# A change to a kernel

A Trainium2 kernel in Tile for eight cores. Each change is traced through the code before it is run; then its result is given, and at the end why.

## The inputs

From the reference program:

~~~python
kernel_name = 'mk_prb_d1_jaxref_r4_b32457'
~~~

The reference program's inputs, by name, type and shape, before any split over the cores:

~~~text
L0_attn_x: bfloat16 [4, 1024, 256]
L0_attn_Wq: bfloat16 [256, 256]
L0_attn_Wk: bfloat16 [256, 64]
L0_attn_Wv: bfloat16 [256, 64]
L0_attn_Wo: bfloat16 [256, 256]
L0_ffn_router_weight: bfloat16 [16, 256]
L0_ffn_router_bias: bfloat16 [16]
L0_ffn_w_gate: bfloat16 [16, 128, 256]
L0_ffn_w_up: bfloat16 [16, 128, 256]
L0_ffn_w_down: bfloat16 [16, 256, 128]
~~~

## The kernel

This version passes the check below.

~~~python
import concourse.bass as bass
import concourse.tile as tile
from concourse import mybir
from concourse.libnrt import (
    PhysicalAddress,
    get_dma_mask_from_physical,
    logical_to_physical_core_id,
)
BF = mybir.dt.bfloat16
F32 = mybir.dt.float32
ACTF = mybir.ActivationFunctionType
ALU = mybir.AluOpType
ENG = mybir.EngineType
AX = mybir.AxisListType
N_RANKS = 8
NJ = 4
NG = 4
NE = 16
def input_shard_spec():
    every = ("core_a", "core_b", "hbm")
    return {
        "L0_attn_x": (("core_a", "core_b"), "hbm", None),
        "L0_ffn_w_gate": (every, None, None),
        "L0_ffn_w_up": (every, None, None),
        "L0_ffn_w_down": (every, None, None),
    }
def _phys(arm, rank):
    first = arm.logical - arm.logical % N_RANKS
    return logical_to_physical_core_id(first + rank, arm.node_id_4 & 1, trn_type="TRN2")
def _send(tcc, arm, to_rank, sem, pairs):
    me, to = arm.pa.phys, _phys(arm, to_rank)
    mask = get_dma_mask_from_physical(me, to)
    pa = PhysicalAddress.from_phys(to)
    engines = [e for e in range(16) if mask >> e & 1]
    per = len(engines) // len(pairs)
    transfers = []
    for k, (src, dst) in enumerate(pairs):
        m = sum(1 << e for e in engines[k * per:(k + 1) * per])
        transfers.append(
            bass.RemoteDMATransfer(
                dma_engine_mask=m,
                srcs=[src],
                dsts=[bass.Dst(dst, rid=pa.rid, pnc=pa.pnc, write_sem=sem.sem)],
                alu_op=bass.HOSTGEN_ALU_COPY,
            )
        )
    tcc.remote_dma_fused(transfers)
def _n_engines(arm, frm, to):
    return bin(get_dma_mask_from_physical(_phys(arm, frm), _phys(arm, to))).count("1")
def kernel(tc, ins, outs):
    nc = tc.nc
    v, act, pe, pool, sp = nc.vector, nc.scalar, nc.tensor, nc.gpsimd, nc.sync
    out = outs[0]
    x_in = ins["L0_attn_x"]
    with (
        tc.manual_schedule(),
        tc.sbuf_pool(name="const", bufs=1) as cp,
        tc.sbuf_pool(name="work", bufs=2) as wp,
        tc.sbuf_pool(name="prob", bufs=26) as prp,
        tc.psum_pool(name="ps_s", bufs=3) as ps_s,
        tc.psum_pool(name="ps_a", bufs=1) as ps_a,
        tc.psum_pool(name="ps_b", bufs=1) as ps_b,
        tc.tile_pool(name="dram", bufs=1, space=bass.MemoryType.DRAM) as dp,
    ):
        x_sb = cp.tile([128, NJ, 256], BF, name="x_sb")
        kvx = cp.tile([128, 2560], BF, name="kvx")
        kvo = cp.tile([128, 2560], BF, name="kvo")
        gath = cp.tile([128, NJ, N_RANKS, 256], BF, name="gath")
        x_v = x_in[0].rearrange("(p j) h -> p j h", j=NJ)
        wk_sb = cp.tile([128, 2, 64], BF, name="wk_sb")
        wv_sb = cp.tile([128, 2, 64], BF, name="wv_sb")
        wq_sb = cp.tile([128, 2, 256], BF, name="wq_sb")
        wg_n = cp.tile([128, 2, 256], BF, name="wg_n")
        wu_n = cp.tile([128, 2, 256], BF, name="wu_n")
        wd_n = cp.tile([128, 2, 2, 128], BF, name="wd_n")
        rw_sb = cp.tile([NE, 256], BF, name="rw_sb")
        bias_b = cp.tile([128, NE], BF, name="bias_b")
        sp.dma_start(out=x_sb[:, 0:2], in_=x_v[:, 0:2])
        act.dma_start(out=x_sb[:, 2:4], in_=x_v[:, 2:4])
        sp.dma_start(out=wk_sb[:], in_=ins["L0_attn_Wk"].rearrange("(c p) n -> p c n", p=128))
        sp.dma_start(out=wq_sb[:], in_=ins["L0_attn_Wq"].rearrange("(c p) n -> p c n", p=128))
        sp.dma_start(out=rw_sb[:], in_=ins["L0_ffn_router_weight"][:, :])
        sp.dma_start(out=wg_n[:], in_=ins["L0_ffn_w_gate"].rearrange("e i h -> i e h"))
        sp.dma_start(out=wu_n[:], in_=ins["L0_ffn_w_up"].rearrange("e i h -> i e h"))
        for e in range(2):
            sp.dma_start(out=wd_n[:, e], in_=ins["L0_ffn_w_down"][e].rearrange("(c p) i -> p c i", p=128))
        sp.dma_start(out=wv_sb[:], in_=ins["L0_attn_Wv"].rearrange("(c p) n -> p c n", p=128))
        sp.dma_start(out=bias_b[:], in_=ins["L0_ffn_router_bias"][:].partition_broadcast(128))
        warm = cp.tile([128, 512], BF, name="warm")
        v.memset(warm[:], 0.0)
        tick = cp.tile([128, 1], F32, name="tick")
        eps = cp.tile([128, 1], F32, name="eps")
        v.memset(eps[:], 1e-5)
        act.activation(tick[:], eps[:], ACTF.Sqrt)
        ident = cp.tile([128, 128], BF, name="ident")
        pool.memset(ident[:], 0.0)
        pool.affine_select(out=ident[:], in_=ident[:], compare_op=ALU.not_equal, fill=1.0,
                           base=0, pattern=[[-1, 128]], channel_multiplier=1)
        wk_p = cp.tile([128, 2, NG, 4, 32], BF, name="wk_p")
        wq_p = cp.tile([128, 2, NG, 4, 32], BF, name="wq_p")
        v.memset(wk_p[:], 0.0)
        v.memset(wq_p[:], 0.0)
        wgu_o = cp.tile([128, 2, 4, 128], BF, name="wgu_o")
        wd_o = cp.tile([128, 2, 2, 128], BF, name="wd_o")
        wgu_a = cp.tile([128, N_RANKS, 2, 4, 128], BF, name="wgu_a")
        wd_a = cp.tile([128, N_RANKS, 2, 2, 128], BF, name="wd_a")
        xT = cp.tile([128, 2, 512], BF, name="xT")
        rwT = cp.tile([128, 2, NE], BF, name="rwT")
        comb = cp.tile([128, NJ, NE], BF, name="comb")
        combT = cp.tile([NE, 512], BF, name="combT")
        cb = cp.tile([128, NE, 512], BF, name="cb")
        scr = dp.tile([NE, 512], BF, name="scr")
        wt = ps_s.tile([128, 2, 8, 128], BF, name="wt", tag="s")
        px = ps_s.tile([128, 2, 2, 512], BF, name="px", tag="s")
        wmp = ps_s.tile([128, 2, 512], F32, name="wmp", tag="s")
        def keep_warm(n):
            for i in range(n):
                pe.matmul(wmp[:, 0, :], lhsT=warm[:, 0:128], rhs=warm[:], start=True, stop=True)
        keep_warm(7)
        for j in range(NJ):
            if j == 2:
                for c in range(2):
                    pe.transpose(px[:, 1, c, 0:NE], rw_sb[:, 128 * c:128 * c + 128], ident[0:NE, 0:NE])
            for c in range(2):
                pe.transpose(px[:, 0, c, 128 * j:128 * j + 128], x_sb[:, j, 128 * c:128 * c + 128], ident[:])
        for e in range(2):
            for c in range(2):
                pe.transpose(wt[:, 0, 4 * e + c, :], wg_n[:, e, 128 * c:128 * c + 128], ident[:])
            for c in range(2):
                pe.transpose(wt[:, 0, 4 * e + 2 + c, :], wu_n[:, e, 128 * c:128 * c + 128], ident[:])
        for e in range(2):
            for c in range(2):
                pe.transpose(wt[:, 1, 2 * e + c, :], wd_n[:, e, c, :], ident[:])
        for g in range(NG):
            pool.tensor_copy(
                wk_p[:, :, g, :, 0:16],
                wk_sb[:, :, 16 * g:16 * g + 16].unsqueeze(2).to_broadcast([128, 2, 4, 16]))
            pool.tensor_copy(
                wq_p[:, :, g, :, 0:16], wq_sb[:, :, 64 * g:64 * g + 64].rearrange("p c (h d) -> p c h d", d=16))
            if g == 0:
                st = cp.tile([128, NJ, 6], F32, name="st")
                mv = cp.tile([128, NJ, 2], F32, name="mv")
                std = cp.tile([128, NJ], F32, name="std")
                rstd = cp.tile([128, NJ], F32, name="rstd")
                xn = cp.tile([128, NJ, 256], BF, name="xn")
                for jj in (0, 2):
                    for j in (jj, jj + 1):
                        v.bn_stats(st[:, j, :], x_sb[:, j, :])
                    for j in (jj, jj + 1):
                        v.bn_aggr(mv[:, j, :], st[:, j, :])
                act.activation(std[:], mv[:, :, 1], ACTF.Sqrt, bias=eps[:, 0:1])
                v.tensor_copy(rwT[:], px[:, 1, :, 0:NE])
                v.reciprocal(rstd[:], std[:])
                act.activation(tick[:], eps[:], ACTF.Exp)
                for j in range(NJ):
                    v.tensor_scalar(
                        xn[:, j, :], x_sb[:, j, :], mv[:, j, 0:1], rstd[:, j:j + 1],
                        op0=ALU.subtract, op1=ALU.mult)
        v_own = kvo[:, 2048:].rearrange("p (j g d) -> p j g d", j=4, g=NG)
        pool.memset(kvo[:, 2048:], 1.0)
        ones = cp.tile([128, 128], BF, name="ones")
        pool.memset(ones[:], 1.0)
        sel = cp.tile([128, 4], BF, name="sel")
        pool.memset(sel[:], 0.0)
        pool.affine_select(out=sel[:], in_=sel[:], compare_op=ALU.not_equal, fill=1.0,
                           base=-16, pattern=[[-32, 4]], channel_multiplier=1)
        tri = cp.tile([128, 4, 4], F32, name="tri")
        pool.memset(tri[:], 1.0)
        pool.affine_select(out=tri[:], in_=tri[:], compare_op=ALU.is_gt, fill=0.0,
                           base=0, pattern=[[1, 4], [-1, 4]], channel_multiplier=0)
        wo_p = cp.tile([128, NG, 256], BF, name="wo_p")
        pool.memset(wo_p[:], 0.0)
        wo_v = ins["L0_attn_Wo"].rearrange("(g h d) n -> h d g n", g=NG, h=4)
        for h in range(4):
            sp.dma_start(out=wo_p[32 * h:32 * h + 16, :, :], in_=wo_v[h])
        xnT = cp.tile([128, 2, 512], BF, name="xnT")
        pts = [ps.tile([128, 512], BF, name="pt", tag="m") for ps in (ps_a, ps_b)]
        for j in range(NJ):
            for c in range(2):
                pe.transpose(pts[c][:, 128 * j:128 * j + 128], xn[:, j, 128 * c:128 * c + 128], ident[:])
        keep_warm(2)
        v.tensor_copy(xnT[:, 0], pts[0][:])
        v.tensor_copy(xnT[:, 1], pts[1][:])
        act.copy(xT[:], px[:, 0])
        v.tensor_copy(wgu_o[:].rearrange("p e b n -> p (e b) n"), wt[:, 0])
        v.tensor_copy(wd_o[:].rearrange("p e b n -> p (e b) n"), wt[:, 1, 0:4])
        qT = cp.tile([128, NG, 512], BF, name="qT")
        pq = {}
        def project(g):
            kp = ps_a.tile([128, 512], F32, name="kp", tag="m")
            qp = ps_b.tile([128, 512], F32, name="qp", tag="m")
            for w_p, o in ((wk_p, kp), (wq_p, qp)):
                for c in range(2):
                    pe.matmul(o[:], lhsT=w_p[:, c, g].rearrange("p h d -> p (h d)"), rhs=xnT[:, c, :],
                              start=c == 0, stop=c == 1)
            pq[g] = (kp, qp)
        def evac_k(g, eng=None):
            if eng is act:
                act.copy(kvo[:, 512 * g:512 * g + 512], pq[g][0][:])
            else:
                v.tensor_copy(kvo[:, 512 * g:512 * g + 512], pq[g][0][:])
        def evac_q(g, lo=0, hi=512):
            v.tensor_copy(qT[:, g, lo:hi], pq[g][1][:, lo:hi])
        def project_v():
            vp = ps_a.tile([128, 4, 64], F32, name="vp", tag="m")
            for j in range(NJ):
                for c in range(2):
                    pe.matmul(vp[:, j, :], lhsT=xnT[:, c, 128 * j:128 * j + 128], rhs=wv_sb[:, c, :],
                              start=c == 0, stop=c == 1)
            v.tensor_copy(v_own[:, :, :, 0:16], vp[:].rearrange("p j (g d) -> p j g d", g=NG))
        with tc.collective(replica_groups=[list(range(N_RANKS))], shared_outs=[kvx[:], gath[:], wgu_a[:], wd_a[:]], sems=3 + NJ) as tcc:
            def send_w(k):
                for dst, src in (((wgu_a, wgu_o), (wd_a, wd_o))[k],):
                    tcc.remote_dma_broadcast_einops(
                        dst[:].rearrange("p r e b n -> p r (e b n)"), src[:].rearrange("p e b n -> p (e b n)"),
                        remote_sem=tcc.sems[1 + NJ + k], repeat="R p f -> S p R f")
            def recv_w(k):
                tcc.wait_inc(tcc.sems[1 + NJ + k], 16, acquire=[(wgu_a, wd_a)[k][:]])
            def send_kv():
                for arm in tc.SwitchCoreId([ENG.Pool], n=256):
                    me = arm.logical % N_RANKS
                    _send(tcc, arm, me ^ 1, tcc.sems[0],
                          [(kvo[:], kvx[:])])
            def recv_kv():
                tcc.wait_inc(tcc.sems[0], 16, acquire=[kvx[:]])
            late = []
            sh = [128, NJ, NE]
            sh4 = [128, NJ, 4, 4]
            def f32t(name, shape):
                return cp.tile(shape, F32, name=name)
            cs, t1, t2, t3 = f32t("cs", [128, NE]), f32t("t1", sh), f32t("t2", sh), f32t("t3", sh)
            th, sc, s = f32t("th", sh), f32t("sc", sh), f32t("s", sh)
            pr, gs, c1, c2 = f32t("pr", [128, 16, 6]), f32t("gs", [128, NJ, 4]), f32t("c1", sh4), f32t("c2", sh4)
            bt, gm, pen = f32t("bt", [128, 16]), f32t("gm", [128, 16]), f32t("pen", [128, 16])
            mk, m8, rp = f32t("mk", [128, 16, 4]), f32t("m8", [128, NJ, 8]), f32t("rp", sh)
            pk, ws, wsum, wr = f32t("pk", sh), f32t("ws", sh), f32t("wsum", [128, NJ]), f32t("wr", [128, NJ])
            lp = wmp[:, 1, 0:(NJ + 1) * NE].rearrange("p (j e) -> p j e", e=NE)
            s4 = s[:].rearrange("p j (g k) -> p (j g) k", k=4)
            other = gs[:].unsqueeze(2).to_broadcast(sh4)
            this = gs[:].unsqueeze(3).to_broadcast(sh4)
            mkj = mk[:].rearrange("p j k -> p (j k)").rearrange("p (j e) -> p j e", e=NE)
            def logits():
                for j in range(NJ):
                    for c in range(2):
                        pe.matmul(lp[:, j, :], lhsT=xT[:, c, 128 * j:128 * j + 128], rhs=rwT[:, c, :],
                                  start=c == 0, stop=c == 1)
                for c in range(2):
                    pe.matmul(lp[:, NJ, :], lhsT=ones[:], rhs=rwT[:, c, :], start=c == 0, stop=c == 1)
            def tt(o, a, b, op):
                return lambda: v.tensor_tensor(o, a, b, op=op)
            def ts(o, a, x, y, op0, op1=None):
                if op1 is None:
                    return lambda: v.tensor_scalar(o, a, x, None, op0=op0)
                return lambda: v.tensor_scalar(o, a, x, y, op0=op0, op1=op1)
            def red(o, a, op):
                return lambda: v.tensor_reduce(o, a, axis=AX.X, op=op)
            chain_a = [
                lambda: v.tensor_copy(cs[:], lp[:, NJ, :]),
                tt(t1[:], cs[:].unsqueeze(1).to_broadcast(sh), mv[:, :, 0:1].to_broadcast(sh), ALU.mult),
                tt(t2[:], lp[:, 0:NJ, :], t1[:], ALU.subtract),
                tt(t3[:], t2[:], rstd[:].unsqueeze(2).to_broadcast(sh), ALU.mult),
            ]
            chain_b = [
                ts(sc[:], th[:], 0.5, 0.5, ALU.mult, ALU.add),
                tt(s[:], sc[:], bias_b[:].unsqueeze(1).to_broadcast(sh), ALU.add),
                tt(pr[:, :, 0:2], s4[:, :, 0:2], s4[:, :, 2:4], ALU.add),
                tt(pr[:, :, 2:4], s4[:, :, 0:4:2], s4[:, :, 1:4:2], ALU.add),
                tt(pr[:, :, 4:5], s4[:, :, 0:1], s4[:, :, 3:4], ALU.add),
                tt(pr[:, :, 5:6], s4[:, :, 1:2], s4[:, :, 2:3], ALU.add),
                red(gs[:].rearrange("p j g -> p (j g)"), pr[:], ALU.max),
                tt(c1[:], other, this, ALU.is_gt),
                tt(c2[:], other, this, ALU.is_equal),
                tt(c2[:], c2[:], tri[:].unsqueeze(1).to_broadcast(sh4), ALU.mult),
                tt(c1[:], c1[:], c2[:], ALU.add),
                red(bt[:], c1[:].rearrange("p j g k -> p (j g) k"), ALU.add),
                ts(gm[:], bt[:], 1.5, None, ALU.is_lt),
                ts(pen[:], gm[:], 1.0, 1e9, ALU.subtract, ALU.mult),
                tt(mk[:], s4, gm[:].unsqueeze(2).to_broadcast([128, 16, 4]), ALU.mult),
                tt(mk[:], mk[:], pen[:].unsqueeze(2).to_broadcast([128, 16, 4]), ALU.add),
            ]
            chain_b += [lambda j=j: v.max(m8[:, j, :], mkj[:, j, :]) for j in range(NJ)]
            chain_b += [lambda: v.tensor_copy(m8[:, :, 4:8], m8[:, :, 0:1].to_broadcast([128, NJ, 4]))]
            chain_b += [lambda j=j: v.match_replace(rp[:, j, :], m8[:, j, :], mkj[:, j, :], -3e38) for j in range(NJ)]
            chain_b += [
                ts(pk[:], rp[:], -1e38, None, ALU.is_lt),
                tt(ws[:], sc[:], pk[:], ALU.mult),
                red(wsum[:], ws[:], ALU.add),
                ts(wsum[:], wsum[:], 1e-20, 0.8, ALU.add, ALU.mult),
                lambda: v.reciprocal(wr[:], wsum[:]),
                tt(comb[:], ws[:], wr[:].unsqueeze(2).to_broadcast(sh), ALU.mult),
            ]
            def step(n):
                for _ in range(min(n, len(chain_b))):
                    chain_b.pop(0)()
            def router_c():
                p3 = ps_b.tile([NE, 512], BF, name="p3", tag="m")
                for j in range(NJ):
                    pe.transpose(p3[:, 128 * j:128 * j + 128], comb[:, j, :], ident[:])
                v.tensor_copy(combT[:], p3[:])
                sp.dma_start(out=scr[:], in_=combT[:])
                for q in range(4):
                    sp.dma_start(out=cb[:, 4 * q:4 * q + 4, :],
                                 in_=scr[4 * q:4 * q + 4, :].partition_broadcast(128))
            hT = cp.tile([128, NE, 512], BF, name="hT")
            plain = []
            def expert(e):
                up = ps_b.tile([128, 512], F32, name="up", tag="m")
                for c in range(2):
                    pe.matmul(up[:], lhsT=wgu_a[:, e // 2, e % 2, 2 + c, :], rhs=xnT[:, c, :], start=c == 0, stop=c == 1)
                gp = ps_a.tile([128, 512], F32, name="gp", tag="m")
                for c in range(2):
                    pe.matmul(gp[:], lhsT=wgu_a[:, e // 2, e % 2, c, :], rhs=xnT[:, c, :], start=c == 0, stop=c == 1)
                uc = wp.tile([128, 512], BF, name="uc", bufs=4)
                if e < 6:
                    v.tensor_copy(uc[:], up[:])
                    plain.append(e)
                else:
                    v.tensor_tensor(uc[:], up[:], cb[:, e, :], op=ALU.mult)
                def rest():
                    thx = wp.tile([128, 512], F32, name="thx")
                    act.activation(thx[:], gp[:], ACTF.Tanh, scale=0.5)
                    a1 = wp.tile([128, 512], BF, name="a1", bufs=4)
                    v.scalar_tensor_tensor(a1[:], thx[:], 1.0, gp[:], op0=ALU.add, op1=ALU.mult)
                    pool.tensor_tensor(hT[:, e, :], a1[:], uc[:], op=ALU.mult)
                late.append(rest)
            def combine(e):
                pool.tensor_tensor(hT[:, e, :], hT[:, e, :], cb[:, e, :], op=ALU.mult)
            on = cp.tile([128, NJ, NG, 128], BF, name="on")
            osb = cp.tile([128, NJ, NG, 128], BF, name="osb")
            probs = {}
            ots = {}
            def av(j, g, sides=(0, 1)):
                if sides[0] == 0:
                    ots[j, g] = ps_b.tile([128, 128], F32, name="ot", tag="m")
                ot = ots[j, g]
                for s in sides:
                    kv = kvo if s == 0 else kvx
                    vv = kv[:, 2048:].rearrange("p (j g d) -> p j g d", j=4, g=NG)
                    for c in range(4):
                        for h in range(4):
                            pe.matmul(ot[32 * h:32 * h + 32, :], lhsT=vv[:, c, g, :],
                                      rhs=probs[j, s, g][h // 2][:, h % 2, c, :],
                                      start=s == 0 and c == 0, stop=s == 1 and c == 3, skip_group_check=True)
                if sides[-1] == 1:
                    v.tensor_copy(osb[:, j, g, :], ot[:])
            rrs = {}
            def post_a(j, gs, ps=ps_b, tag="m"):
                sm = ps.tile([128, 16], F32, name="sm", tag=tag)
                for g in gs:
                    pe.matmul(sm[:, 4 * g:4 * g + 4], lhsT=osb[:, j, g, :], rhs=sel[:], start=True, stop=True)
                rr = wp.tile([128, 16], BF, name="rr")
                with nc.allow_low_precision("the normalizer is rounded as the probabilities are"):
                    v.reciprocal(rr[:, 4 * gs[0]:4 * gs[-1] + 4], sm[:, 4 * gs[0]:4 * gs[-1] + 4])
                rrs[j] = rr
            def post_b(j, gs, ps=ps_b, tag="m"):
                rr = rrs[j]
                rb = ps.tile([128, NG, 128], F32, name="rb", tag=tag)
                for g in gs:
                    for h in range(4):
                        pe.matmul(rb[32 * h:32 * h + 32, g, :],
                                  lhsT=rr[:, 4 * g + h:4 * g + h + 1].to_broadcast([128, 32]),
                                  rhs=ident[:], start=True, stop=True)
                sl = slice(gs[0], gs[-1] + 1)
                v.tensor_tensor(on[:, j, sl], osb[:, j, sl], rb[:, sl], op=ALU.mult)
            ys = {}
            def y_ffn(j, lo, hi):
                if lo == 0:
                    ys[j] = ps_a.tile([128, 256], F32, name="y", tag="m")
                for e in range(lo, hi):
                    pe.matmul(ys[j][:], lhsT=hT[:, e, 128 * j:128 * j + 128],
                              rhs=wd_a[:, e // 2, e % 2].rearrange("p c i -> p (c i)"), start=e == 0, stop=False)
            def y_attn(j, gs):
                for g in gs:
                    pe.matmul(ys[j][:], lhsT=on[:, j, g, :], rhs=wo_p[:, g, :], start=False, stop=g == NG - 1)
                if gs[-1] == NG - 1:
                    ob = wp.tile([128, 256], BF, name="ob")
                    v.tensor_tensor(ob[:], ys[j][:], x_sb[:, j, :], op=ALU.add)
                    ys[j] = ob
            def emit(j):
                ob = ys[j]
                for arm in tc.SwitchCoreId([ENG.Pool, ENG.SP], n=256):
                    me = arm.logical % N_RANKS
                    if me:
                        _send(tcc, arm, 0, tcc.sems[1 + j], [(ob[:], gath[:, j, me, :])])
                    else:
                        total = sum(_n_engines(arm, r, 0) for r in range(1, N_RANKS))
                        tcc.wait_inc(tcc.sems[1 + j], total, acquire=[gath[:, j]])
                        o_v = out.rearrange("b (s p j) h -> p (b s) j h", s=2, j=NJ)
                        sp.dma_start(out=o_v[:, 0, j, :], in_=ob[:])
                        sp.dma_start(out=o_v[:, 1:N_RANKS, j, :], in_=gath[:, j, 1:N_RANKS, :])
            pairs = [(0, 0, g) for g in range(NG)] + [(1, 0, g) for g in range(NG)]
            pairs += [(0, 1, g) for g in range(NG)] + [(1, 1, g) for g in range(NG)]
            pairs += [(j, s, g) for j in (2, 3) for g in range(NG) for s in range(2)]
            def scores(i):
                j, s, g = pairs[i]
                kv = kvo if s == 0 else kvx
                t = [ps_s.tile([128, 2, 4, 128], F32, name="sc_t", tag="s") for _ in range(2)]
                for c in range(4):
                    for h in range(4):
                        pe.matmul(t[h // 2][:, h % 2, c, :],
                                  lhsT=kv[32 * h:32 * h + 32, 512 * g + 128 * c:512 * g + 128 * c + 128],
                                  rhs=qT[32 * h:32 * h + 32, g, 128 * j:128 * j + 128],
                                  start=True, stop=True)
                return t
            avs = {}
            for g in range(NG):
                avs[9 + g] = (0, g)
                avs[13 + g] = (1, g)
                avs[18 + 2 * g] = (2, g)
                if g < 3:
                    avs[26 + 2 * g] = (3, g)
            ALL = (0, 1, 2, 3)
            units = []
            for j in range(NJ):
                first = 25 if j == 2 else 20
                if j < 3:
                    units.append((first, 0.2, post_a, (j, ALL)))
                for q in range(4):
                    units.append((20, 0.53, y_ffn, (j, 4 * q, 4 * q + 4)))
                    if q == 1 and j < 3:
                        units.append((20, 0.4, post_b, (j, ALL)))
                if j < 3:
                    units.append((20, 0.53, y_attn, (j, ALL)))
                    units.append((20, 0.0, emit, (j,)))
            logits()
            project(0)
            evac_k(0, act)
            for f in chain_a[:3]:
                f()
            evac_q(0, 0, 128)
            cur = scores(0)
            chain_a[3]()
            evac_q(0, 128, 512)
            project(1)
            evac_k(1)
            evac_q(1, 0, 128)
            send_w(0)
            credit = 0.0
            units_j = [0, 1, 2]
            for i in range(32):
                if i < 31:
                    if i == 6:
                        recv_kv()
                    if i in avs:
                        av(*avs[i])
                    nxt = scores(i + 1)
                probs[pairs[i]] = []
                for k in range(2):
                    p = prp.tile([128, 2, 4, 128], BF, name="pr_t")
                    act.activation(p[:].rearrange("p a b c -> p (a b c)"),
                                   cur[k][:].rearrange("p a b c -> p (a b c)"), ACTF.Exp, scale=0.25)
                    probs[pairs[i]].append(p)
                    if i == 0 and k == 0:
                        act.activation(th[:], t3[:], ACTF.Tanh, scale=0.5)
                cur = nxt
                for f in late:
                    f()
                late.clear()
                if i == 0:
                    evac_q(1, 128, 512)
                    project(2)
                    step(2)
                    evac_k(2)
                    step(2)
                    evac_q(2)
                    step(2)
                    project(3)
                    evac_k(3)
                    step(2)
                    evac_q(3)
                    step(3)
                elif i == 1:
                    project_v()
                    send_kv()
                    step(2)
                    step(99)
                    send_w(1)
                elif i == 3:
                    router_c()
                    recv_w(0)
                if 4 <= i < 20:
                    expert(i - 4)
                if i >= 9 and plain:
                    combine(plain.pop(0))
                if i == 19:
                    recv_w(1)
                if i >= 20:
                    credit = min(credit, 0.5) + 1.45 - (0.63 if i in avs else 0.0)
                    if units and units[0][2] is emit:
                        units.pop(0)[2](units_j.pop(0))
                    while units and credit > 0 and units[0][0] <= i:
                        _, cost, f, a = units.pop(0)
                        f(*a)
                        credit -= cost
                        if f is y_attn:
                            break
            for _, _, f, a in units:
                f(*a)
            post_a(3, (0, 1, 2), ps_s, "s")
            post_b(3, (0, 1, 2), ps_s, "s")
            y_attn(3, (0, 1, 2))
            av(3, 3)
            post_a(3, (3,))
            post_b(3, (3,))
            y_attn(3, (3,))
            emit(3)
~~~

## The check

Each version is built for the chip and then run in the instruction-level simulator with its race detector on. The run must end, and the outputs must be finite and agree with the reference within bounds. A version can fail by a data race, a semaphore race, a deadlock, NaN or inf, wrong values, a read of memory that it has not written, or a refusal by the build. The simulator fills memory that was never written with NaN and refuses most reads of bytes that still belong to an earlier tile. Tile gives a tile its slot at its first write; tiles of one tag take their slots in the order in which the code first writes them, while other ready work may be reordered; a deadlock over slots is found when the kernel is built.

## Change 1, to the kernel above

~~~diff
--- before.py
+++ after.py
@@ -156,6 +156,15 @@
                     v.tensor_scalar(
                         xn[:, j, :], x_sb[:, j, :], mv[:, j, 0:1], rstd[:, j:j + 1],
                         op0=ALU.subtract, op1=ALU.mult)
+        selq = cp.tile([128, NG, 16], BF, name="selq")
+        pool.memset(selq[:], 0.0)
+        for h in range(4):
+            pool.memset(selq[32 * h:32 * h + 32].rearrange("p g m -> p (g m)")[:, h:64:20], 1.0)
+        k2m = cp.tile([16, 1], F32, name="k2m")
+        k2x = cp.tile([16, 1], F32, name="k2x")
+        q2m = cp.tile([16, 1], F32, name="q2m")
+        big = cp.tile([32, 32], F32, name="big")
+        pool.memset(big[:], 0.0)
         v_own = kvo[:, 2048:].rearrange("p (j g d) -> p j g d", j=4, g=NG)
         pool.memset(kvo[:, 2048:], 1.0)
         ones = cp.tile([128, 128], BF, name="ones")
@@ -208,7 +217,7 @@
                     pe.matmul(vp[:, j, :], lhsT=xnT[:, c, 128 * j:128 * j + 128], rhs=wv_sb[:, c, :],
                               start=c == 0, stop=c == 1)
             v.tensor_copy(v_own[:, :, :, 0:16], vp[:].rearrange("p j (g d) -> p j g d", g=NG))
-        with tc.collective(replica_groups=[list(range(N_RANKS))], shared_outs=[kvx[:], gath[:], wgu_a[:], wd_a[:]], sems=3 + NJ) as tcc:
+        with tc.collective(replica_groups=[list(range(N_RANKS))], shared_outs=[kvx[:], gath[:], wgu_a[:], wd_a[:], k2x[:]], sems=4 + NJ) as tcc:
             def send_w(k):
                 for dst, src in (((wgu_a, wgu_o), (wd_a, wd_o))[k],):
                     tcc.remote_dma_broadcast_einops(
@@ -221,6 +230,70 @@
                     me = arm.logical % N_RANKS
                     _send(tcc, arm, me ^ 1, tcc.sems[0],
                           [(kvo[:], kvx[:])])
+            sq = cp.tile([128, NG, 512], BF, name="sq")
+            def squares(src, g):
+                pool.tensor_tensor(sq[:, g], src, src, op=ALU.mult)
+            def norms(o, ps):
+                n2 = ps.tile([16, 512], F32, name="n2", tag="m")
+                for g in range(NG):
+                    pe.matmul(n2[:], lhsT=selq[:, g], rhs=sq[:, g], start=g == 0, stop=g == NG - 1)
+                v.tensor_reduce(o[:], n2[:], axis=AX.X, op=ALU.max)
+            def send_k2():
+                for arm in tc.SwitchCoreId([ENG.Pool], n=256):
+                    me = arm.logical % N_RANKS
+                    _send(tcc, arm, me ^ 1, tcc.sems[3 + NJ], [(k2m[:], k2x[:])])
+            def recv_k2():
+                tcc.wait_inc(tcc.sems[3 + NJ], 16, acquire=[k2x[:]])
+            def flag():
+                km = cp.tile([16, 1], F32, name="km")
+                v.tensor_tensor(km[:], k2m[:], k2x[:], op=ALU.max)
+                v.tensor_tensor(big[0:16, 0:1], q2m[:], km[:], op=ALU.mult)
+                bigT = cp.tile([32, 32], F32, name="bigT")
+                v.transpose(bigT[:], big[:])
+                bm = cp.tile([1, 1], F32, name="bm")
+                v.tensor_reduce(bm[:], bigT[0:1, :], axis=AX.X, op=ALU.max)
+                fl = cp.tile([1, 1], mybir.dt.int32, name="fl")
+                v.tensor_scalar(fl[:], bm[:], 16.0 * 3600.0, None, op0=ALU.is_gt)
+                return nc.values_load(fl[0:1, 0:1], engines=[ENG.PE, ENG.Activation, ENG.DVE],
+                                      min_val=0, max_val=1)
+            def with_row_max(done, ahead, ahead_t):
+                onec = cp.tile([128, 1], F32, name="onec")
+                v.tensor_reduce(onec[:], sel[:], axis=AX.X, op=ALU.add)
+                mxs = cp.tile([128, 2, NJ * NG * 4], F32, name="mxs")
+                for j in range(NJ):
+                    for g in range(NG):
+                        for h in range(4):
+                            for s_, (kv, ps) in enumerate(((kvo, ps_a), (kvx, ps_b))):
+                                t = ps.tile([128, 512], F32, name="qk", tag="m")
+                                pe.matmul(t[:], lhsT=qT[32 * h:32 * h + 32, g, 128 * j:128 * j + 128],
+                                          rhs=kv[32 * h:32 * h + 32, 512 * g:512 * g + 512], start=True, stop=True)
+                                n = (j * NG + g) * 4 + h
+                                v.tensor_reduce(mxs[:, s_, n:n + 1], t[:], axis=AX.X, op=ALU.max)
+                mneg = cp.tile([128, NJ * NG, 128], BF, name="mneg")
+                v.memset(mneg[:], 0.0)
+                v.tensor_tensor(mxs[:, 0], mxs[:, 0], mxs[:, 1], op=ALU.max)
+                v.tensor_scalar(mneg[:, :, 16:128:32], mxs[:, 0].rearrange("p (a h) -> p a h", h=4), -1.0, None,
+                                op0=ALU.mult)
+                for j in range(NJ):
+                    for g in range(NG):
+                        t = ps_a.tile([128, 128], BF, name="mt", tag="m")
+                        pe.transpose(t[:], mneg[:, j * NG + g, :], ident[:])
+                        qs = qT[:, g, 128 * j:128 * j + 128]
+                        v.tensor_tensor(qs, qs, t[:], op=ALU.add)
+                for kv in (kvo, kvx):
+                    v.tensor_scalar(kv[:, 0:2048], kv[:, 0:2048], onec[:, 0:1], None, op0=ALU.add)
+                for i in range(done):
+                    j, s_, g = pairs[i]
+                    kv = kvo if s_ == 0 else kvx
+                    for h in range(4):
+                        t = (ps_a, ps_b)[h % 2].tile([128, 4, 128], F32, name="sr", tag="m")
+                        for c in range(4):
+                            pe.matmul(t[:, c, :],
+                                      lhsT=kv[32 * h:32 * h + 32, 512 * g + 128 * c:512 * g + 128 * c + 128],
+                                      rhs=qT[32 * h:32 * h + 32, g, 128 * j:128 * j + 128], start=True, stop=True)
+                        act.activation(probs[pairs[i]][h // 2][:, h % 2].rearrange("p c q -> p (c q)"),
+                                       t[:].rearrange("p c q -> p (c q)"), ACTF.Exp, scale=0.25)
+                scores(ahead, ahead_t)
             def recv_kv():
                 tcc.wait_inc(tcc.sems[0], 16, acquire=[kvx[:]])
             late = []
@@ -391,10 +464,11 @@
             pairs = [(0, 0, g) for g in range(NG)] + [(1, 0, g) for g in range(NG)]
             pairs += [(0, 1, g) for g in range(NG)] + [(1, 1, g) for g in range(NG)]
             pairs += [(j, s, g) for j in (2, 3) for g in range(NG) for s in range(2)]
-            def scores(i):
+            def scores(i, t=None):
                 j, s, g = pairs[i]
                 kv = kvo if s == 0 else kvx
-                t = [ps_s.tile([128, 2, 4, 128], F32, name="sc_t", tag="s") for _ in range(2)]
+                if t is None:
+                    t = [ps_s.tile([128, 2, 4, 128], F32, name="sc_t", tag="s") for _ in range(2)]
                 for c in range(4):
                     for h in range(4):
                         pe.matmul(t[h // 2][:, h % 2, c, :],
@@ -456,6 +530,9 @@
                 for f in late:
                     f()
                 late.clear()
+                if i == 8:
+                    with tc.If(unsafe > 0):
+                        with_row_max(9, 9, nxt)
                 if i == 0:
                     evac_q(1, 128, 512)
                     project(2)
@@ -475,9 +552,19 @@
                     step(2)
                     step(99)
                     send_w(1)
+                    for g in range(NG):
+                        squares(kvo[:, 512 * g:512 * g + 512], g)
                 elif i == 3:
+                    norms(k2m, ps_a)
+                    send_k2()
+                    for g in range(NG):
+                        squares(qT[:, g, :], g)
                     router_c()
                     recv_w(0)
+                elif i == 6:
+                    recv_k2()
+                    norms(q2m, ps_a)
+                    unsafe = flag()
                 if 4 <= i < 20:
                     expert(i - 4)
                 if i >= 9 and plain:
~~~

### Trace

1. The hunks in order.
 - Constants: `selq` [128,4,16] BF, `k2m`, `k2x`, `q2m` [16,1] F32 and `big` [32,32] F32, with Pool memsets.
 - Collective: `k2x` joins `shared_outs`, and sems go from 3+NJ=7 to 4+NJ=8.
 - New helpers: `squares` (Pool, `sq`), `norms` (PE and DVE, PSUM tag "m"), `send_k2`/`recv_k2` (sem index 7), `flag`, `with_row_max`.
 - `scores` takes optional tiles.
 - Loop: an `If` at i=8, squares at i=1, norms, send and squares at i=3, receive, norms and flag at i=6.

2. `selq[32*h:32*h+32]...[:, h:64:20]`. For h=0 the columns are 0,20,40,60; for h=3 they are 3,23,43,63. Column 16g+m = h+20g gives m=4g+h, so each (g,h) has its own output row, all inside 64. The zero memset covers the rest, both on Pool, with Tile tracking the overlap. Partition starts 0,32,64,96 with 32 rows are ordinary.

3. `norms`: is every operand written and legal? `lhsT=selq[:, g]` is [128,16], `rhs=sq[:, g]` is [128,512], and the output [16,512] F32 is 2048 bytes, one bank. Start is at g=0 and stop at g=3, one group in its own bank. `sq` comes from Pool reading `kvo[:, 512*g...]` or `qT`, both SBUF; all four kvo and qT groups are evacuated during i=0, before the i=1 and i=3 squares. The second round of squares overwrites `sq` after the first norms' matmuls read it, a tracked write-after-read. The DVE max reduces PSUM to F32 in SBUF. Legal.

4. Does an extra tile on ps_a's single slot deadlock? The order of first writes is kp(3), vp (i=1), n2 (i=3), gp of experts 0 and 1 (i=4,5), n2 (i=6), gp of expert 2. At i=6 the gp of expert 1 has its last readers in `rest`, which runs from `late` earlier in the same trip. So its release precedes n2 in code. At i=3, vp was already copied at i=1. No cycle.

5. `send_k2`/`recv_k2`: can the semaphore be shared? Weights use 1+NJ+k = 5 and 6, outputs use 1..4, kv uses 0, so 7 is new and below 8. `_send` with one pair uses every engine of the mask to `me ^ 1`. The kv transfer by the same route is awaited as 16, so the route has 16 engines. `k2m` has 16 partitions, one per engine. Each core issues one send and one wait, so no other increment meets this wait. The send comes at i=3 and the wait at i=6 on every core, so the partners do not wait in a ring. `k2m` is never rewritten after the send, and `k2x` is written only by the peer. The Trainium skill's DMA page says small transfers cost read-modify-write, a speed matter.

6. Pool ordering: four squares of kvo, then `send_k2`, which waits for the DVE reduce, which waits for PE, which waits for those squares already issued. Then come the qT squares, which wait for the first norms' PE reads. All point backward.

7. `flag`: `big` is zeroed whole, and DVE writes `[0:16,0:1]`. A 32×32 DVE transpose fits the VectorE block size that the Trainium skill gives on its VectorE page. Row 0 of `bigT` holds 16 products and 16 zeros; the reduction reads partition 0 only. `fl` becomes 0 or 1 as int32, within min 0 and max 1. `unsafe` is set at i=6 and used at i=8, so the name exists. The threshold 16·3600 on |q|²|k|² corresponds to a scaled score of 60, so the untaken branch leaves exp finite.

8. Does the `If` body use an engine without the register? Its instructions are `v`, `pe` and `act`; the load names PE, Activation and DVE. No Pool, SP or remote send stands inside, so cores may decide differently without hanging each other.

9. The body, if taken. `onec` sums `sel` along the row: 1 at partitions 16,48,80,112, else 0. Rows 16..31 of each block in kvo and qT are zero through the memset of `wk_p`/`wq_p`, so kv row 16 becomes 1 and q row 16 becomes -max. The product is qk-max, right up to a per-query factor that normalization cancels. `mneg[:, :, 16:128:32]` has columns 16+32h, matching after transpose. mxs index (j·4+g)·4+h ends at 63 of 64.

10. Do different row tiles collide in one PSUM bank there? The Trainium skill's PSUM page says concurrent writes by different row tiles to one bank are an error. For qk, h changes the row tile, but each h takes a new ps_a or ps_b tile, released only after DVE's reduction. For `sr`, h=0 and h=2 share ps_a, with ACT's exp between. In `scores(9, nxt)` each h keeps its own bank, as `t[h // 2][:, h % 2]` gives, and the earlier pass put the same row tile there. Closed.

11. Are tiles live across the `If`? At i=8, `late` has been flushed, so gp and up of expert 3 are read; the first `av` opens `ot` at i=9. `probs` for pairs 0..8 exist, since the exp of pair 8 runs above. `nxt` holds scores(9) with both tiles still unread. kvx for pairs 8 and later was acquired at i=6. The in-place add to kvo must follow the remote send's read of kvo; Tile tracks that source access, as it must for the rotating `ob`.

12. Space: the old pools sum to about 192.4 thousand bytes (const about 125.7, prob 53.2, work 13.4). New tiles add about 9.1 thousand (`sq` 4096, `mneg` 4096, `mxs` 512, the rest small), for about 201.5 thousand against about 212,800. That leaves about 11 KiB. PSUM tags are unchanged: 6+1+1 banks.

13. The forecast is a pass. The riskiest access is the conditional rewrite of `probs`, `qT` and kv inside the `If`; it is closed by the flush of `late`, by first use of `av` at i=9, and by the engine list matching the body. The remaining doubt is how the builder treats a branch inside a manual schedule, which the printed lines do not show.

Verdict before the run: it passes the check (chance of passing: 72 in 100).

### Result

The version passed the check.

## Why change 1 passed

A near version deadlocked:

~~~text
concourse.bass_interp.DeadlockException: Deadlock detected!
Tile qk_1241 (needed by I-1237, BassTileConditionalBlock from kernel.py::570) is waiting for a slot of tag 'm' of pool 'ps_a' (bufs=1); all of that tag's slots are held by gp_1232.
If the tiles on a line above must be live at the same time, raise bufs= for their tag or give some of them another tag.
Core 0, ins I-1912, InstMatmult from kernel.py::414 deadlocked waiting for instruction I-1684, InstActivation from kernel.py::294 to complete in instruction I-1912
Core 0, ins I-1912, InstMatmult from kernel.py::414 deadlocked waiting for instruction I-1237, BassTileConditionalBlock from kernel.py::570 to start in instruction I-1912
[cut]
~~~

From that version to this one:

~~~diff
--- before.py
+++ after.py
@@ -531,4 +531,7 @@
                     f()
                 late.clear()
+                if i == 8:
+                    with tc.If(unsafe > 0):
+                        with_row_max(9, 9, nxt)
                 if i == 0:
                     evac_q(1, 128, 512)
@@ -567,7 +570,4 @@
                 if i >= 9 and plain:
                     combine(plain.pop(0))
-                if i == 8:
-                    with tc.If(unsafe > 0):
-                        with_row_max(9, 9, nxt)
                 if i == 19:
                     recv_w(1)
~~~

The easiest place to break is the single slot of tag "m" in `ps_a`. `with_row_max` takes it again and again inside the `If`, first as `qk`. `expert(e)` takes it as `gp`, but its readers, the Tanh and `scalar_tensor_tensor`, sit in `rest`, which `late.append(rest)` defers to the next trip.

Here the `If` stands right after `for f in late: f()` and `late.clear()` at i = 8. That flush emits expert 3's readers, and `expert(i - 4)`, which opens expert 4's `gp`, comes later in the trip. No unread `gp` is held when the branch begins.

The near version put the same `If` after `expert(i - 4)`. Expert 4's `gp` was then open, with its readers due only in trip 9, behind the branch. The message says so: `qk_1241`, needed by the conditional block I-1237, waits for `ps_a` tag `m` (bufs=1), "held by gp_1232". The message does not name the expert, but at i = 8 only `expert(4)` is emitted between the two places of the `If`, so `gp_1232` is expert 4's. I-1684 is not a reader of that tile: counted through the hunk headers, line 294 is the Exp in `with_row_max` that rewrites `probs`, inside the branch, and line 414 is the matmul of `av`, which reads `probs` and so waits for the branch.

The deciding rule comes from the code and the message: under `tc.manual_schedule()`, where every engine keeps the written order, a one-slot tile must have all its readers emitted before a conditional block that needs the slot. That Tile schedules an `If` as one unit comes from its documented behaviour.

On a chip. No chip run of this version is shown, and a pass in the simulator leaves that open.

The trace in hindsight. The forecast was right. Step 11 decided it: "`late` has been flushed, so gp and up of expert 3 are read", though it did not spell out that `qk` needs that slot.

Step 3 is false in "all four kvo and qT groups are evacuated during i=0": group 0, and group 1 except q columns 128 to 512, are evacuated before the loop. The squares still come later, so its finding stands.

Step 5's "one per engine" and step 11's tracking of the send's read of `kvo` rested on inference.

The result settles step 13's doubt about building a branch inside the manual schedule, and that the new exchange passes the detector. Whether the branch was taken is not printed, so the values from `with_row_max` count as not run.

To carry over. When a conditional block that allocates from a one-slot tag is placed in a loop with deferred readers, check that every earlier tile of that tag has had its readers emitted before the block, and that the next such tile opens after it.
